# A change to a kernel

A Trainium2 kernel in raw Bass. Each change is traced through the code before it is run; then its result is given, and at the end why.

## The inputs

From the reference program:

~~~python
kernel_name = 'mk_decoder_preln_d2_seqx_r8_2bd516'
~~~

The reference program's inputs, by name, type and shape:

~~~text
x: float32 [16, 128, 128]
ctx_1024: float32 [16, 128, 128]
mask_Bx1xS2_if1: int32 [16, 1, 128]
mask_Bx1xSxS2_if1: int32 [16, 1, 128, 128]
L0_attn_w_ln_z: float32 [128, 128]
L0_attn_b_ln_z: float32 [128]
L0_attn_w_dt: float32 [128, 128]
L0_attn_b_dt: float32 [128]
L0_attn_w_y: float32 [128, 128]
L0_attn_b_y: float32 [128]
L0_attn_w_yact: float32 [128, 128]
L0_attn_b_yact: float32 [128]
L0_attn_h0: float32 [128]
L0_attn_w_fc: float32 [512, 128]
L0_attn_b_fc: float32 [512]
L0_attn_w_fcact: float32 [512, 128]
L0_attn_b_fcact: float32 [512]
L0_attn_w_out: float32 [128, 512]
L0_attn_b_out: float32 [128]
L0_attn_g_sio: float32 [128]
L0_attn_g_ffn: float32 [128]
L0_xattn_Wq: float32 [128, 128]
L0_xattn_bq: float32 [128]
L0_xattn_Wk: float32 [128, 128]
L0_xattn_bk: float32 [128]
L0_xattn_Wv: float32 [128, 128]
L0_xattn_bv: float32 [128]
L0_xattn_Wo: float32 [128, 128]
L0_xattn_bo: float32 [128]
L0_ffn_shared_gate: float32 [256, 128]
L0_ffn_shared_up: float32 [256, 128]
L0_ffn_shared_down: float32 [128, 256]
L0_ffn_gate_w: float32 [8, 128, 256]
L0_ffn_up_w: float32 [8, 128, 256]
L0_ffn_down_w: float32 [8, 256, 128]
L0_ffn_router_w: float32 [8, 128]
L0_ffn_routing_bias: float32 [8]
L1_attn_Wq: float32 [128, 128]
L1_attn_bq: float32 [128]
L1_attn_Wk: float32 [128, 128]
L1_attn_bk: float32 [128]
L1_attn_Wv: float32 [128, 128]
L1_attn_bv: float32 [128]
L1_attn_Wo: float32 [128, 128]
L1_attn_bo: float32 [128]
L1_xattn_Wv: float32 [128, 128]
L1_xattn_Wk: float32 [128, 128]
L1_xattn_Wq: float32 [128, 128]
L1_xattn_Wo: float32 [128, 128]
L1_xattn_bo: float32 [128]
L1_ffn_waff: float32 [8, 128]
L1_ffn_W1: float32 [8, 128, 512]
L1_ffn_b1: float32 [8, 512]
L1_ffn_W2: float32 [8, 512, 128]
L1_ffn_b2: float32 [8, 128]
L1_ffn_affinity_threshold: float32 []
~~~

## The kernel

This version passes the check below. Parts that the changes do not touch are left out, as marked.

~~~python
import concourse.bass as bass
from concourse import mybir
from contextlib import ExitStack, contextmanager
B, S, D, H = 16, 128, 128, 16
DH = D // H
NBLK = 4
GB = B // NBLK
BT = GB * S
NPAIR = NBLK // 2
NSTEP = 8
SB = B // NSTEP
ST = SB * S
# ... lines 13 to 24 left out
HB = B // 2
NT0 = (HB * S * TOPK + E0 * (S - 1)) // S
# ... lines 27 to 30 left out
STAGES = ["ctx", "sio", "ffn", "qp0", "ac0", "po0", "moe0", "qp1", "ac1", "po1", "qp2", "ac2", "po2",
# ... lines 32 to 49 left out
class Chain:
    def __init__(self, eng, sem, settled=None):
        self.eng, self.sem, self.base, self.k, self.settled = eng, sem, 0, 0, settled
    def settle(self):
        self.eng.sem_inc(self.settled, 1)
# ... lines 55 to 59 left out
    def __call__(self, ins, settle=False):
# ... lines 61 to 63 left out
        if settle:
            self.settle()
# ... lines 66 to 73 left out
def program(nc, t):
    f32, bf16, i32 = mybir.dt.float32, mybir.dt.bfloat16, mybir.dt.int32
    ALU, ACT, AX = mybir.AluOpType, mybir.ActivationFunctionType, mybir.AxisListType
    with ExitStack() as ctx:
# ... lines 78 to 85 left out
        x0_scr = [nc.dram_tensor("x0_scr%d" % h, (NT0 * S, D), f32, kind="Internal").ap() for h in range(2)]
# ... lines 87 to 105 left out
        halves = sb("halves", [128, 2, 4 * B])
        eps_tile = sb("eps_tile", [128, GB]); inv_d = sb("inv_d", [128, GB])
        keymask = sb("keymask", [B, S], bf16); one_row = sb("one_row", [H, ST], bf16)
        bn = sb("bn", [128, GB, 6]); mv_b = sb("mv_b", [128, GB, 2]); mv = sb("mv", [128, B, 2]); rstd = sb("rstd", [128, B])
        rr = sb("rr", [128, B]); r2 = sb("r2", [128, B]); ssq = sb("ssq", [128, B])
        ps_a = sb("ps_a", [128, GB]); ps_b = sb("ps_b", [128, GB])
        xn_tm = sb("xn_tm", [128, 2, GB, D]); nT = sb("nT", [128, 2, BT])
        wa = sb("wa", [128, 2, 2 * BT]); wb = sb("wb", [128, 2, 2 * BT])
        f = sb("f", [128, 6, BT])
        parts = sb("parts", [128, 2, NPART, BT], bf16)
        oT = sb("oT", [128, 2, BT])
        stack = sb("stack", [128, 4, H * ST], bf16)
        qflat = [stack[:, 0, :], stack[:, 1, :], wb[:, :, :].rearrange("p a n -> p (a n)").bitcast(bf16)]
        kflat = [stack[:, 2, :], stack[:, 3, :], f[:, 0:4, :].rearrange("p a n -> p (a n)").bitcast(bf16)]
        qst = [x.rearrange("p (h t) -> p h t", h=H) for x in qflat]
        kst = [x.rearrange("p (h t) -> p h t", h=H) for x in kflat]
        v0x = sb("v0x", [128, B, H, VC]); v2x = sb("v2x", [128, B, H, VC])
        vx = [v0x, v0x, v2x]
        attnT = y_tok
        negm = sb("negm", [128, H, SB]); mp = sb("mp", [128, 2, H, SB], bf16); mT = sb("mT", [64, S], bf16)
        rec = sb("rec", [128, H]); o_tok = sb("o_tok", [128, 2, H, DH])
        qn = sb("qn", [128, S]); top8 = sb("top8", [128, 8]); selT = sb("selT", [128, B, H])
        sel = sb("sel", [128, S])
        rl = sb("rl", [128, B, E0]); pr = sb("pr", [128, B, E0])
        pick = sb("pick", [128, 4, B * E0])
        junk = [pick[:, k, :] for k in range(4)]
        top_p = sb("top_p", [128, 2, B]); wts = sb("wts", [128, 2, B]); wsum = sb("wsum", [128, B])
        num = sb("num", [128, B, E1]); aff = sb("aff", [128, B, E1]); oh = sb("oh", [128, B, E1])
        a1 = sb("a1", [128, B, E1]); wn = sb("wn", [128, E1]); own = sb("own", [128, B]); mx = sb("mx", [128, B])
        xnorm = sb("xnorm", [128, B]); asum = sb("asum", [128, 1]); capv = sb("capv", [128, 1])
        negthr = sb("negthr", [128, 1]); rank = sb("rank", [128, B])
        affT = sel; ohT = sb("ohT", [128, S])
        b2s = qn
        step128 = sb("step128", [128, B])
        tile_no = sb("tile_no", [128, NT])
        out_row = sb("out_row", [128, B])
        rt = selT[:, :, :].rearrange("p b h -> p (b h)")
        tot_e, tiles_e, end_e, start_e, base_e = (rt[:, k * E1:(k + 1) * E1] for k in range(5))
        pos, pos_i = rt[:, 48:64], rt[:, 64:80].bitcast(i32)
        te = rt[:, 80:80 + NT + 6]
        pair, pair_i = rt[:, 112:112 + NT + 3], rt[:, 144:144 + NT + 3].bitcast(i32)
        tot_s, cum_s, excl_s, off_s = (f[:, 2, k * S:(k + 1) * S] for k in range(4))
        gb = rl[:, :, :].rearrange("p b e -> p (b e)")[:, 0:E1 * 4]
        hot = [pick[:, k, :].rearrange("p (b e) -> p b e", e=E0) for k in range(2)]
        cand = pick[:, 2, :].rearrange("p (b e) -> p b e", e=E0)
# ... lines 151 to 158 stand in the diff
        xs0 = room[:, 0:2 * NT0 * D].rearrange("p (t d) -> p t d", d=D)
        second = room[:, 2 * NT0 * D:(2 * NT0 + B) * D].rearrange("p (b d) -> p b d", d=D)
        late_nT = f[:, 0:2, :]
        low = stack[:, 0:2, :].rearrange("p a n -> p (a n)").bitcast(f32)
        high = stack[:, 2:4, :].rearrange("p a n -> p (a n)").bitcast(f32)
        b1_bc = low.rearrange("p (e n) -> p e n", e=E1)
        idle_e = high[:, 0:E1 * D].rearrange("p (e d) -> p e d", e=E1)
        xs = high[:, E1 * D:].rearrange("p (t d) -> p t d", t=NT)
        ys = f[:, :, :].rearrange("p k n -> p (k n)").rearrange("p (t d) -> p t d", t=NT)
        mask_i = wa[:, :, :].rearrange("p a n -> p (a n)").bitcast(i32).rearrange("p (b s) -> p b s", b=B)
        km_all = y_tok[:, :, :].rearrange("p b d -> p (b d)").bitcast(i32)
        km_i = wb[0:B, 0, 0:S].bitcast(i32)
        aff_rows = wa[:, :, :].rearrange("p a n -> p (a n)").rearrange("p (b s) -> p b s", b=B)
        v_batch = [f[:, 4, j * 256:j * 256 + (H - 1) * VC + 32] for j in range(2)]
        o_wide = f[:, 5, :]
        ps = ctx.enter_context(nc.psum_tensor("ps", [128, 8, 512], f32))
        T, U = ps[:, 0, :], ps[:, 1, :]
        A = [ps[:, 2, :], ps[:, 3, :]]
        Bk = [ps[:, 4:6, :], ps[:, 6:8, :]]
        BF = [b.rearrange("p a n -> p (a n)") for b in Bk]
        hT = Handoff(sem, "bankT", 1, dict(moe1=NT, ctx=4, sio=8, ffn=8, qp0=4, ac0=40, po0=4, moe0=4, qp1=8, ac1=40,
                                            po1=4, qp2=4, ac2=40, po2=4, aff=4, route=2))
        hU = Handoff(sem, "bankU", 1, dict(ctx=4, sio=4, ac0=16, moe0=2, qp1=2, ac1=16, ac2=16, aff=4, route=3))
        hA = Handoff(sem, "bankA", 2, dict(ctx=8, sio=4, ffn=4, ac0=64, moe0=4, qp1=4, ac1=64, ac2=64, moe1=NT))
        hB = Handoff(sem, "bankB", 2, dict(ctx=4, sio=4, ffn=16, qp0=4, ac0=32, po0=4, moe0=8, qp1=4, ac1=32,
                                           po1=4, qp2=4, ac2=32, po2=4, route=2))
        hXN = Handoff(sem, "xn_tm", 2, dict(ctx=4, sio=4, ffn=4, qp0=4, qp1=4, qp2=4, aff=4, moe1=NT))
        hNT = Handoff(sem, "nT", 2, dict(ctx=4, sio=4, ffn=4, qp0=4, moe0=2, qp1=4, qp2=4, aff=4, moe1=NT))
        hWA = Handoff(sem, "wa", 2, dict(sio=4, ffn=16, ac0=32, moe0=4, ac1=32, ac2=32, moe1=NT))
        hWB = Handoff(sem, "wb", 2, dict(sio=4, ffn=16, moe0=4, moe1=NT))
        hOT = Handoff(sem, "oT", 2, dict(sio=4, ffn=4, po0=4, po1=4, po2=4))
        half = dict(ctx=4, qp0=2, qp1=4, qp2=2)
        hP = [Handoff(sem, "parts%d" % s, 1, half, unit=P_UNIT) for s in range(2)]
        hO = Handoff(sem, "o_tok", 2, dict(ac0=16, ac1=16, ac2=16))
        hFV = [Handoff(sem, "to_split%d" % s, 1, half) for s in range(2)]
        hF45 = Handoff(sem, "f45", 2, dict(sio=4, qp1=4))
        hVB = Handoff(sem, "v_batch", 2, dict(ac0=16, ac1=16, ac2=16))
        hOW = Handoff(sem, "o_wide", 1, dict(ac0=16, ac1=16, ac2=16))
        hG = Handoff(sem, "gelu", 2, dict(moe1=NT))
# ... lines 198 to 203 left out
        dve_chain = sem("dve_chain"); pool_chain = sem("pool_chain"); act_chain = sem("act_chain")
        pool_settled = sem("pool_settled"); dve_settled = sem("dve_settled"); pe_settled = sem("pe_settled")
        stats_done = sem("stats_done"); rstd_done = sem("rstd_done")
# ... lines 207 to 220 left out
        rows_back = [sem("rows_back%d" % n) for n in range(NBLK)]; moe0_done = sem("moe0_done")
# ... lines 222 to 229 left out
        ys_raw = sem("ys_raw"); ys_ready = sem("ys_ready"); ys_stored = sem("ys_stored"); gathered = [sem("gathered%d" % k) for k in range(NBLK)]
        x_done = sem("x_done"); out_stored = sem("out_stored")
        def blk(tile, b, n=GB):
            return tile[:, bass.ts(b, n), :]
# ... lines 234 to 243 left out
        N0 = 2 * NT0
        PER = -(-NT0 // G0)
        def group(k):
            h, lo = k // PER, k % PER * G0
            return h, h * NT0 + lo, min(G0, NT0 - lo)
        def group_of(x):
            h, i = x // NT0, x % NT0
# ... lines 251 to 257 left out
        STAT = {s: 4 * k for k, s in enumerate(["sio", "qp0", "moe0", "qp1", "qp2", "aff"])}
# ... lines 259 to 268 left out
        def split(eng, link, stage, s, u, rope, keys=None):
            v, r, part = f[:, 2 * s, :], f[:, 2 * s + 1, :], parts[:, s]
            eng.wait_ge(hFV[s].filled, hFV[s].at(stage, u))
            link.settle()
            if rope:
                link(eng.tensor_tensor(v, v, r, ALU.add), settle=True)
            if keys is not None:
                link(eng.scalar_tensor_tensor(out=v, in0=keys, scalar=0.0, in1=v, op0=ALU.not_equal, op1=ALU.mult),
                     settle=True)
            eng.wait_ge(hP[s].freed, hP[s].free(stage, u))
            link.settle()
            link(eng.tensor_copy(part[:, 0, :], v), settle=True)
            link(eng.tensor_tensor(r, v, part[:, 0, :], ALU.subtract), settle=True)
            link(eng.tensor_copy(part[:, 1, :], r), settle=True)
            link.release(eng.tensor_tensor(part[:, 2, :], r, part[:, 1, :], ALU.subtract),
                         hP[s].filled, hP[s].at(stage, u), hFV[s].freed)
        block = ctx.enter_context(nc.Block())
        @block.sync
        def _(sp):
# ... lines 288 to 291 left out
            for b in range(NBLK):
# ... lines 293 to 327 left out
            def routed_transfers():
                for h in range(2):
                    sp.wait_ge(slots_scattered[h], 16 * HB * TOPK)
                    for k, (lo, hi) in enumerate(((0, G0), (G0, NT0))):
                        sp.dma_start(xs0[:, h * NT0 + lo:h * NT0 + hi, :],
                                     x0_scr[h][lo * S:hi * S].rearrange("(r p) d -> p r d", p=S))\
                          .then_inc(slots_loaded[h][k], 16)
                for k in range(2 * PER):
                    h, lo, n = group(k)
                    sp.wait_ge(slot_out, lo + n)
                    row = (lo - h * NT0) * S
                    sp.dma_start(x0_scr[h][row:row + n * S].rearrange("(r p) d -> p r d", p=S), xs0[:, lo:lo + n, :])\
                      .then_inc(slots_stored[h], 16)
            def attention_loads(a, queries, keys):
                stage, per = "qp%d" % a, len(queries) + len(keys)
                store_pair(stage, 0, queries, keys)
                if a == 1:
                    sp.wait_ge(moe0_done, 1)
# ... lines 346 to 358 left out
            for i in range(NPAIR):
# ... lines 360 to 378 left out
            for h in range(2):
                sp.dma_start(x0_scr[h].rearrange("(r p) d -> p r d", p=S),
                             sel[:, :].unsqueeze(1).broadcast_to([128, NT0, D])).then_inc(zero0_stored, 16)
            attention_loads(0, [q_scr[0]], [])
            routed_transfers()
            attention_loads(1, [q_scr[1]], [k_scr[1]])
            attention_loads(2, [q_scr[2]], [])
            sp.wait_ge(stack_freed, 3 * NSTEP + 3)
            sp.dma_start(low, t["b1"].rearrange("e n -> (e n)").partition_broadcast(128)).then_inc(b1_loaded, 16)
            sp.wait_ge(xs_scattered, 16 * B)
            for k, (lo, hi) in enumerate(((0, 4), (4, NT))):
                sp.dma_start(xs[:, lo:hi, :], xs_scr[lo * S:hi * S].rearrange("(r p) d -> p r d", p=S))\
                  .then_inc(xs_loaded[k], 16)
            with sp.Fori(0, NT // 2) as i:
                sp.wait_ge(ys_ready, i * 2 + 2)
                sp.dma_start(ys_scr[bass.ts(i, 2 * S)].rearrange("(r p) d -> p r d", p=S), ys[:, bass.ts(i, 2), :])\
                  .then_inc(ys_stored, 16)
            with sp.Fori(0, NBLK) as b:
                sp.wait_ge(x_done, b + 1)
                sp.dma_start(t["out"][bass.ts(b, GB)].rearrange("b t d -> t b d"), blk(x_tok, b)).then_inc(out_stored, 16)
            sp.wait_ge(out_stored, 16 * NBLK)
        @block.gpsimd
        def _(g):
            chain = Chain(g, pool_chain, pool_settled)
            def link(ins):
                chain(ins, settle=True)
            for r in rings:
                g.sem_inc(r.freed, r.depth * r.unit)
            g.sem_inc(stack_freed, 3)
            g.memset(ident[:, :], 0.0)
            g.memset(v0x[:, :, :, :], 1.0)
            g.memset(v2x[:, :, :, :], 1.0).then_inc(zero_ready, 1)
            g.wait_ge(zero_ready, 1)
            link(g.affine_select(out=ident[:, :], in_=ident[:, :], compare_op=ALU.not_equal, fill=1.0, base=0,
                                 pattern=[[-1, 128]], channel_multiplier=1))
            g.memset(halves[:, 0, :], -0.5)
            g.memset(halves[:, 1, :], 0.5)
            g.memset(eps_tile[:, :], LN_EPS)
            g.memset(inv_d[:, :], 1.0 / D)
            g.memset(one_row[:, :], 1.0).then_inc(one_rows, 1)
            g.memset(sel[:, :], 0.0).then_inc(zero_ready, 1)
            g.wait_ge(zero_ready, 2)
            g.wait_ge(w_loaded[0], W_LOADS[0])
# ... lines 422 to 434 stand in the diff
                        split(g, chain, stage, 1, i * per + p, rope)
            def attention(a):
                stage = "ac%d" % a
                g.wait_ge(hF45.freed, hF45.at(stage, 1))
                link(g.memset(f[:, 4:6, :], 0.0))
                g.wait_ge(v0_ready, NBLK if a == 0 else 2 * NBLK)
                g.wait_ge(v2_ready, NBLK)
                with chain.loop(NSTEP, 0) as n:
                    for j in range(2):
                        k = n * 2 + j
                        g.wait_ge(hVB.freed, hVB.at(stage, k))
                        chain.settle()
                        g.tensor_copy(v_batch[j][:, 0:H * VC],
                                      vx[a][:, bass.ds(k, 1), :, :].rearrange("p o h c -> p (o h c)"))\
                         .then_inc(hVB.filled, 1)
            with chain.loop(NBLK, 7) as b:
                q4 = bass.ts(b, GB)
                g.wait_ge(stats_done, b + 1)
                chain.settle()
                link(g.tensor_tensor(ps_a[:, :], mv[:, q4, 1], eps_tile[:, :], ALU.add))
                link(g.tensor_tensor(rstd[:, q4], ps_a[:, :], halves[:, 0, 0:GB], ALU.pow))
                link(g.tensor_tensor(ps_a[:, :], rstd[:, q4], rstd[:, q4], ALU.mult))
                link(g.tensor_tensor(ps_a[:, :], ps_a[:, :], mv[:, q4, 1], ALU.mult))
                link(g.tensor_scalar(ps_a[:, :], ps_a[:, :], RMS_EPS, None, ALU.add))
                link(g.tensor_tensor(ps_b[:, :], ps_a[:, :], halves[:, 0, 0:GB], ALU.pow))
                link(g.tensor_tensor(rr[:, q4], ps_b[:, :], rstd[:, q4], ALU.mult))
                g.sem_inc(rstd_done, 1)
            split_stage("ctx", 2)
            g.memset(ones[:, :], 1.0)
            g.memset(head_cols[:, :], 0.0)
            g.memset(batch_rows[:, :], 1.0)
            g.memset(earlier[:, :], 1.0)
            g.memset(causal[:, :], 0.0)
            g.iota(rev[:, :], [[-1, E1]], base=E1, channel_multiplier=0, allow_small_or_imprecise_dtypes=True)
            g.iota(step128[:, :], [[S, B]], base=0, channel_multiplier=0, allow_small_or_imprecise_dtypes=True)
            g.iota(tile_no[:, :], [[1, NT]], base=0, channel_multiplier=0, allow_small_or_imprecise_dtypes=True)
            g.iota(out_row[:, :], [[S, B]], base=NT * S, channel_multiplier=1, allow_small_or_imprecise_dtypes=True)
            link(g.tensor_copy(identb[:, :], ident[:, :]))
            link(g.affine_select(out=causal[:, :], in_=causal[:, :], compare_op=ALU.is_ge, fill=NEG, base=0,
                                 pattern=[[-1, 128]], channel_multiplier=1))
            link(g.affine_select(out=earlier[:, :], in_=earlier[:, :], compare_op=ALU.is_gt, fill=0.0, base=0,
                                 pattern=[[-1, 128]], channel_multiplier=1))
            link(g.affine_select(out=batch_rows[:, :], in_=batch_rows[:, :], compare_op=ALU.is_ge, fill=0.0, base=0,
                                 pattern=[[-E1, B]], channel_multiplier=1))
            link(g.affine_select(out=batch_rows[:, :], in_=batch_rows[:, :], compare_op=ALU.is_ge, fill=0.0,
                                 base=E1 - 1, pattern=[[E1, B]], channel_multiplier=-1))
            for d in range(DH):
                link(g.affine_select(out=head_cols[:, 7 * H:8 * H], in_=head_cols[:, 7 * H:8 * H],
                                     compare_op=ALU.not_equal, fill=1.0, base=-H * d, pattern=[[-1, H]],
                                     channel_multiplier=1))
            g.sem_inc(consts_ready, 1)
            with chain.loop(NBLK, 4) as b:
                q4 = bass.ts(b, GB)
                g.wait_ge(x1_done, b + 1)
                chain.settle()
                link(g.tensor_tensor(blk(x_tok, b), blk(x_tok, b), blk(y_tok, b), ALU.add))
                g.wait_ge(ssq_done, b * GB + GB)
                chain.settle()
                link(g.tensor_tensor(ps_b[:, :], ssq[:, q4], inv_d[:, :], ALU.mult))
                link(g.tensor_scalar(ps_a[:, :], ps_b[:, :], RMS_EPS, None, ALU.add))
                link(g.tensor_tensor(r2[:, q4], ps_a[:, :], halves[:, 0, 0:GB], ALU.pow))
                g.sem_inc(r2_done, 1)
            stats("qp0")
            split_stage("qp0", 1, True)
            attention(0)
            stats("moe0")
            g.wait_ge(zero0_stored, 32)
            g.wait_ge(pos0_ready, 1)
            for h in range(2):
                for b in range(h * HB, (h + 1) * HB):
                    for k in range(TOPK):
                        g.indirect_dma_start(x0_scr[h], bass.IndirectOffsetOnAxis(ap=pos0_i[:, k * B + b:k * B + b + 1], axis=0),
                                             y_tok[:, b, :], None).then_inc(slots_scattered[h], 16)
# ... lines 508 to 513 stand in the diff
                        g.indirect_dma_start(dst[:, b, :], None, x0_scr[h],
                                             bass.IndirectOffsetOnAxis(ap=pos0_i[:, k * B + b:k * B + b + 1], axis=0))\
# ... lines 516 to 523 stand in the diff
            attention(2)
            stats("aff")
            g.wait_ge(wn_raw, 1)
            g.tensor_tensor(wn[:, :], wn[:, :], halves[:, 1, 0:E1], ALU.pow).then_inc(wn_ready, 1)
            g.wait_ge(ssq_done, 2 * B)
            g.tensor_tensor(xnorm[:, :], ssq[:, :], halves[:, 1, 0:B], ALU.pow).then_inc(xnorm_ready, 1)
            g.wait_ge(pos_ready, 1)
            g.wait_ge(xhat_ready, NBLK)
            g.wait_ge(zero_stored, 32)
            for b in range(B):
                g.indirect_dma_start(xs_scr, bass.IndirectOffsetOnAxis(ap=pos_i[:, b:b + 1], axis=0), y_tok[:, b, :],
                                     None).then_inc(xs_scattered, 16)
            g.wait_ge(te_ready, 1)
            def tile_in(x, p):
                g.wait_ge(hXN.freed, hXN.at("moe1", x))
                chain.settle()
                g.tensor_copy(xn_tm[:, p, 0, :], tile_of(xs, x)).then_inc(hXN.filled, 1)
            def tile_out(x):
                _, e = experts_of(g, x + 3)
                g.wait_ge(ys_raw, x + 1)
                chain.settle()
                y = tile_of(ys, x)
                g.tensor_tensor(y, y, idle_e[:, bass.ds(e, 1), :].rearrange("p o d -> p (o d)"), ALU.subtract)\
                 .then_inc(ys_ready, 1)
            AHEAD = 6
            for x in range(AHEAD):
                if x % 4 == 0:
                    g.wait_ge(xs_loaded[x // 4], 16)
                tile_in(x, x % 2)
            with g.Fori(0, (NT - AHEAD) // 2) as i:
                for p in range(2):
                    tile_in(i * 2 + (AHEAD + p), p)
                    tile_out(i * 2 + p)
            for x in range(NT - AHEAD, NT):
                tile_out(x)
            g.wait_ge(ys_stored, 16 * (NT // 2))
            for b in range(B):
                g.indirect_dma_start(y_tok[:, b, :], None, ys_scr,
                                     bass.IndirectOffsetOnAxis(ap=pos_i[:, b:b + 1], axis=0))\
                 .then_inc(gathered[b // GB], 16)
        @block.scalar
        def _(act):
# ... lines 566 to 585 left out
            with link.loop(NPAIR, 0) as i:
                for p in range(2):
                    transposed("ctx", i, i * 2 + p, p)
                for p in range(2):
                    act.wait_ge(hA.filled, hA.at("ctx", i * 4 + 2 * p + 1))
                    link.release(act.activation(v2x[:, bass.ts(i * 2 + p, GB), :, 0:DH],
# ... lines 592 to 599 left out
            with link.loop(NPAIR, 0) as i:
# ... lines 601 to 622 left out
            with link.loop(NPAIR, 0) as i:
# ... lines 624 to 639 left out
            def query_stage(a):
                stage = "qp%d" % a
                with link.loop(NPAIR, 0) as i:
                    for p in range(2):
                        transposed(stage, i, i * (4 if a == 1 else 2) + p, p)
                    for p in range(2):
                        n = i * 2 + p
                        if a == 0:
                            continue
                        act.wait_ge(hB.filled, hB.at(stage, n))
                        if a == 1:
                            for q, bias in enumerate(("bq1", "bk1")):
                                act.wait_ge(hFV[q].freed, hFV[q].at(stage, n))
                                act.activation(f[:, 2 * q, :], Bk[p][:, q, :], ACT.Identity, bias=col[bias])\
                                   .then_inc(hFV[q].filled, 1)
                            act.wait_ge(hF45.freed, hF45.at(stage, n))
                            link.release(act.activation(f[:, 4 + p, :], Bk[p][:, 0, :], ACT.Abs, bias=col["bq1"]),
                                         hF45.filled, hF45.at(stage, n), hB.freed)
                        else:
                            act.sem_inc(hNT.freed, 1)
                            act.wait_ge(hFV[p].freed, hFV[p].at(stage, i))
                            link.release(act.activation(f[:, 2 * p, :], Bk[p][:, 0, :], ACT.Copy),
                                         hFV[p].filled, hFV[p].at(stage, i), hB.freed)
# ... lines 663 to 702 left out
            def output_stage(a):
                stage = "po%d" % a
                with link.loop(NPAIR, 0) as i:
# ... lines 706 to 711 left out
            query_stage(0)
# ... lines 713 to 718 left out
            for n in range(2, NBLK):
# ... lines 720 to 723 left out
            for n in range(NBLK):
# ... lines 725 to 734 left out
            act.wait_ge(hWA.freed, hWA.at("moe0", NBLK + 1))
# ... lines 736 to 747 left out
            query_stage(1)
            attention(1)
            output_stage(1)
            query_stage(2)
# ... lines 752 to 754 left out
            with link.loop(NPAIR, 0) as i:
                for p in range(2):
# ... lines 757 to 764 left out
                    act.activation(y_tok[:, bass.ts(i * 2 + p, GB), :], xn_tm[:, p], ACT.Copy).then_inc(xhat_ready, 1)
# ... lines 766 to 793 left out
        def _(v):
            link = Chain(v, dve_chain, dve_settled)
            def statistics(b):
                link.settle()
                for j in range(GB):
                    last = v.bn_stats(bn[:, j, :], x_tok[:, bass.ds(b * GB + j, 1), :].rearrange("p o d -> p (o d)"))
                link(last, settle=True)
                for j in range(GB):
                    last = v.bn_aggr(mv_b[:, j, :], bn[:, j, :])
                link(last)
                v.tensor_copy(mv[:, bass.ts(b, GB), :], mv_b[:, :, :]).then_inc(stats_done, 1)
            def normalise(stage, i, p, r=rstd, src=x_tok, sub=True):
                v.wait_ge(hXN.freed, hXN.at(stage, i * 2 + p))
                for j in range(GB):
                    tok = bass.ds(i * 8 + (4 * p + j), 1)
                    x_j = src[:, tok, :].rearrange("p o d -> p (o d)")
                    if sub:
                        last = v.tensor_scalar(xn_tm[:, p, j, :], x_j, mv[:, tok, 0], r[:, tok], ALU.subtract, ALU.mult)
# ... lines 812 to 814 left out
            def ln_wait(stage, i, p):
                v.wait_ge(rstd_done, i * 2 + (STAT[stage] + p + 1))
            v.wait_ge(x_loaded, 16 * NBLK)
            with link.loop(NBLK, 2) as b:
                statistics(b)
# ... lines 820 to 830 left out
            def values(stage, i, p, k, bias, ready):
                v.wait_ge(hA.filled, hA.at(stage, k))
                s = 0 if stage == "ctx" else p
                link.release(v.tensor_tensor(v0x[:, bass.ts(i * 2 + p, GB), :, 0:DH],
# ... lines 835 to 839 left out
            with link.loop(NPAIR, 2 * 5) as i:
                for p in range(2):
                    rope("ctx", i, p, 0, i * 2 + p, "bk0", "bk0s")
                    values("ctx", i, p, i * 4 + 2 * p, bv0, i * 2 + (p + 1))
                    split(v, link, "ctx", 0, i * 2 + p, True, keys=km_all[:, bass.ts(i * 2 + p, BT)])
# ... lines 845 to 848 left out
            with link.loop(NPAIR, 2) as i:
                for p in range(2):
                    ln_wait("sio", i, p)
                    for j in range(GB):
                        tok = bass.ds(i * 8 + (4 * p + j), 1)
                        v.tensor_scalar(y_tok[:, tok, :].rearrange("p o d -> p (o d)"),
                                        x_tok[:, tok, :].rearrange("p o d -> p (o d)"), mv[:, tok, 0], rstd[:, tok],
# ... lines 856 to 862 left out
                    v.wait_ge(hF45.freed, hF45.at("sio", n))
                    for j in range(GB):
                        c = slice(j * S, (j + 1) * S)
                        last = v.tensor_tensor_scan(f[:, 4 + p, c], wb[:, p, c], f[:, p, c], col["h0"],
                                                    ALU.mult, ALU.add)
                    link.release(last, hF45.filled, hF45.at("sio", n), hWA.freed)
                for p in range(2):
                    n = i * 2 + p
                    v.wait_ge(hU.filled, hU.at("sio", n))
                    v.sem_inc(hF45.freed, 1)
                    v.wait_ge(hOT.freed, hOT.at("sio", n))
                    link.release(v.scalar_tensor_tensor(out=oT[:, p, :], in0=U, scalar=col["b_y"], in1=wb[:, p, BT:],
                                                        op0=ALU.add, op1=ALU.mult),
                                 hOT.filled, hOT.at("sio", n), hU.freed, hWB.freed)
                for p in range(2):
                    n = i * 2 + p
                    v.wait_ge(hT.filled, hT.at("sio", i * 4 + (2 + p)))
                    v.sem_inc(hOT.freed, 1)
                    y_b = y_tok[:, bass.ts(n, GB), :].rearrange("p b d -> p (b d)")
                    link.release(v.tensor_tensor(y_b, y_b, T, ALU.add), x1_done, n + 1, hT.freed)
            def add_output(stage, n, k):
                v.wait_ge(hT.filled, hT.at(stage, k))
                v.sem_inc(hOT.freed, 1)
                x_b = x_tok[:, bass.ts(n, GB), :].rearrange("p b d -> p (b d)")
                link.release(v.tensor_tensor(x_b, x_b, T, ALU.add), hT.freed, hT.freed_at(stage, k))
                statistics(n)
            with link.loop(NPAIR, 4) as i:
                for p in range(2):
                    v.wait_ge(r2_done, i * 2 + (p + 1))
                    normalise("ffn", i, p, r=r2, src=y_tok, sub=False)
                for p in range(2):
                    for c in range(4):
                        k = 4 * p + c
                        v.wait_ge(hWA.filled, hWA.at("ffn", i * 8 + k))
                        v.wait_ge(hWB.freed, hWB.at("ffn", i * 8 + k))
                        link.release(v.scalar_tensor_tensor(out=wb[:, k % 2, 0:BT], in0=Bk[k % 2][:, 0, :],
                                                            scalar=col["b_fc%d" % c], in1=wa[:, k % 2, 0:BT],
                                                            op0=ALU.add, op1=ALU.mult),
                                     hWB.filled, hWB.at("ffn", i * 8 + k), hB.freed, hWA.freed)
# ... lines 902 to 909 stand in the diff
                    for p in range(2):
                        if a == 0:
                            rope(stage, i, p, p, i, "bq0", "bq0s")
                            v.sem_inc(hNT.freed, 1)
                            if p == 0:
                                split(v, link, stage, 0, i, True)
                        if a == 1:
                            values(stage, i, p, i * 2 + p, bv1, i * 2 + (NBLK + p + 1))
                            v.sem_inc(hNT.freed, 1)
                            split(v, link, stage, 0, i * 2 + p, False)
                        if a == 2 and p == 0:
                            split(v, link, stage, 0, i, False)
                    if a == 1:
                        v.wait_ge(hU.filled, hU.at(stage, i))
                        v.sem_inc(hF45.freed, 2)
                        v.wait_ge(zero_stored, 32)
                        link(v.tensor_copy(qn[:, :], U[:, 0:S]), settle=True)
                        v.sem_inc(hU.freed, 1)
                        for _ in range(NTOP // 8):
                            link(v.max(top8[:, :], qn[:, :]), settle=True)
                            link(v.match_replace(qn[:, :], top8[:, :], qn[:, :], -1.0), settle=True)
                        link(v.tensor_scalar(sel[:, :], qn[:, :], 0.0, None, ALU.is_lt))
                        v.sem_inc(sel_ready, 1)
                        v.wait_ge(hT.filled, hT.at(stage, i * 4 + 2))
                        link(v.tensor_copy(selT[:, bass.ts(i, 8), :].rearrange("p b h -> p (b h)"), T[:, 0:S]))
                        v.sem_inc(hT.freed, 1)
            def attention(a):
                stage = "ac%d" % a
                def maxima(n, u):
                    j, g4 = u // 4, u % 4
                    v.wait_ge(hA.filled, hA.at(stage, n * 8 + u))
                    v.tensor_reduce(negm[:, g4 * 4:g4 * 4 + 4, j], A[u % 2].rearrange("p (h k) -> p h k", h=4),
                                    AX.X, ALU.max, negate=True).then_inc(hA.freed, 1)
                def m_parts(n):
                    v.wait_ge(hA.freed, hA.freed_at(stage, n * 8 + 7))
                    link(v.tensor_copy(mp[:, 0], negm[:, :, :]))
                    v.tensor_tensor(mp[:, 1], negm[:, :, :], mp[:, 0], ALU.subtract).then_inc(mp_ready, 1)
                def m_store(n, k):
                    v.wait_ge(hT.filled, hT.at(stage, k))
# ... lines 949 to 986 left out
            def output_stage(a):
                stage = "po%d" % a
                with link.loop(NPAIR, 4) as i:
# ... lines 990 to 994 left out
            query_stage(0)
# ... lines 996 to 999 left out
            for n in range(NBLK):
                ln_wait("moe0", n // 2, n % 2)
                for j in range(GB):
                    tok = n * GB + j
                    last = v.tensor_scalar(y_tok[:, tok, :], x_tok[:, tok, :], mv[:, tok, 0:1], rstd[:, tok:tok + 1],
# ... lines 1005 to 1067 left out
            for k, src in enumerate((tot0, cum0)):
                last = v.tensor_reduce(pos0[:, k * B:(k + 1) * B].rearrange("p (h b) -> p h b", h=2), heb(src), AX.X, ALU.add)
            link(last)
            link(v.tensor_copy(pos0_i, pos0))
            v.sem_inc(pos0_ready, 1)
            hte = [128, NT0, E0]
            for h in range(2):
                last = v.tensor_tensor(ended0[:, h * NT0 * E0:(h + 1) * NT0 * E0].rearrange("p (t e) -> p t e", e=E0),
                                       tile_no[:, 0:NT0].unsqueeze(2).broadcast_to(hte),
                                       end_g[:, h * E0:(h + 1) * E0].unsqueeze(1).broadcast_to(hte), ALU.is_ge)
            link(last)
            link(v.tensor_reduce(te0, ended0.rearrange("p (t e) -> p t e", e=E0), AX.X, ALU.add))
            link(v.tensor_scalar(te0, te0, float(E0 - 1), None, ALU.min))
            link(v.tensor_copy(te0_i, te0))
            v.sem_inc(te0_ready, 1)
            shared_hidden(1)
            shared_add(0)
            shared_hidden(2)
            shared_add(1)
            shared_hidden(3)
            shared_add(2)
            shared_add(3)
            def combine(b):
                n = b // GB
                if b % GB == 0:
                    v.wait_ge(rows_back[n], 16 * GB * TOPK)
                for k, src in enumerate((y_tok, second)):
                    link(v.scalar_tensor_tensor(out=x_tok[:, b, :], in0=src[:, b, :], scalar=wts[:, k, b:b + 1],
                                                in1=x_tok[:, b, :], op0=ALU.mult, op1=ALU.add))
            for x in range(N0 + 1):
                if x < N0:
                    v.wait_ge(silu_done, x + 1)
                    v.tensor_tensor(wa[:, x % 2, BT:BT + I0], wa[:, x % 2, 0:I0], A[x % 2][:, I0:2 * I0], ALU.mult)\
                     .then_inc(prod_done, 1)
                if x >= 1:
                    y = x - 1
                    v.wait_ge(prod_T, y + 1)
                    if y >= 2:
                        v.wait_ge(down_done, y - 1)
# ... lines 1107 to 1119 stand in the diff
            attention(2)
            output_stage(2)
            for h in hFV:
                v.wait_ge(h.freed, h.at("aff", 0))
            v.wait_ge(route_pe, 1)
            link(v.tensor_copy(wn[:, :], U[:, 0:E1]))
            v.sem_inc(wn_raw, 1)
            with link.loop(NPAIR, 0) as i:
                for p in range(2):
                    ln_wait("aff", i, p)
                    normalise("aff", i, p)
                for p in range(2):
                    n = i * 2 + p
                    v.wait_ge(hU.filled, hU.at("aff", n))
                    v.sem_inc(hNT.freed, 1)
                    link.release(v.tensor_copy(num[:, bass.ts(n, GB), :].rearrange("p b e -> p (b e)"), U[:, 0:GB * E1]),
                                 num_ready, n + 1, hU.freed)
            v.wait_ge(wn_ready, 1)
            v.wait_ge(xnorm_ready, 1)
            be = [128, B, E1]
            link(v.tensor_tensor(a1[:, :, :], xnorm[:, :].unsqueeze(2).broadcast_to(be),
                                 wn[:, :].unsqueeze(1).broadcast_to(be), ALU.mult))
            link(v.tensor_scalar(a1[:, :, :], a1[:, :, :], 1e-9, None, ALU.add))
            link(v.reciprocal(a1[:, :, :], a1[:, :, :]))
            link(v.tensor_tensor(aff[:, :, :], num[:, :, :], a1[:, :, :], ALU.mult))
            v.tensor_reduce(asum[:, :], aff[:, :, :].rearrange("p b e -> p (b e)"), AX.X, ALU.add).then_inc(asum_ready, 1)
            link(v.tensor_reduce(own[:, :], aff[:, :, :], AX.X, ALU.max))
            own_b = own[:, :].unsqueeze(2).broadcast_to(be)
            link(v.tensor_tensor(oh[:, :, :], aff[:, :, :], own_b, ALU.is_equal))
            link(v.tensor_tensor(oh[:, :, :], oh[:, :, :], rev[:, :].unsqueeze(1).broadcast_to(be), ALU.mult))
            link(v.tensor_reduce(mx[:, :], oh[:, :, :], AX.X, ALU.max))
            link(v.tensor_tensor(oh[:, :, :], oh[:, :, :], mx[:, :].unsqueeze(2).broadcast_to(be), ALU.is_equal))
            v.sem_inc(aff_ready, 1)
            v.wait_ge(hT.filled, hT.at("route", 0))
            link(v.tensor_copy(affT[:, :], T[:, 0:S]))
            v.sem_inc(hT.freed, 1)
            v.wait_ge(hT.filled, hT.at("route", 1))
            link(v.tensor_copy(ohT[:, :], T[:, 0:S]))
# ... lines 1158 to 1164 left out
            for c in range(NBLK):
# ... lines 1166 to 1222 left out
            for n in range(NBLK):
# ... lines 1224 to 1242 left out
            for n in range(NBLK):
# ... lines 1244 to 1247 left out
        def _(pe):
# ... lines 1249 to 1269 left out
            with pe.Fori(0, NPAIR) as i:
# ... lines 1271 to 1285 left out
            with pe.Fori(0, NPAIR) as i:
# ... lines 1287 to 1305 left out
            with pe.Fori(0, NPAIR) as i:
# ... lines 1307 to 1327 left out
            def query_stage(a):
                stage = "qp%d" % a
                all_free(stage, hB)
                with pe.Fori(0, NPAIR) as i:
                    for p in range(2):
                        normalised(stage, i, i * (4 if a == 1 else 2) + p, p)
                    for p in range(2):
                        n = i * 2 + p
                        pe.wait_ge(hNT.filled, hNT.at(stage, n))
                        pe.wait_ge(hB.freed, hB.at(stage, n))
                        names = (("wq0", "wq0s"), ("wq1", "wk1"), ("wq2",))[a]
                        for q, name in enumerate(names):
                            last = mm(Bk[p][:, q, :], w[name][:, :], nT[:, p, :], start=True, stop=True)
                        last.then_inc(hB.filled, 1)
                        if a == 1:
                            pe.wait_ge(hA.freed, hA.at(stage, n))
                            tokens_out(A[p], p, w["wv1"][:, :], D, hA.filled)
                    if a == 1:
                        pe.wait_ge(hU.freed, hU.at(stage, i))
                        for b in range(8):
                            if b % 4 == 0:
                                pe.wait_ge(hF45.filled, hF45.at(stage, i * 2 + b // 4))
                            last = mm(U[:, 0:S], head_cols[:, (7 - b) * H:(15 - b) * H],
                                      f[:, 4 + b // 4, (b % 4) * S:(b % 4 + 1) * S], start=(b == 0), stop=(b == 7))
                        last.then_inc(hU.filled, 1)
                        pe.wait_ge(sel_ready, i + 1)
                        pe.wait_ge(hT.freed, hT.at(stage, i * 4 + 2))
                        tr(T[:, 0:S], sel[:, :], ident[:, :]).then_inc(hT.filled, 1)
                        pe.wait_ge(hT.freed, hT.at(stage, i * 4 + 3))
                        pe.sem_inc(hT.filled, 1)
                        pe.sem_inc(hT.freed, 1)
# ... lines 1359 to 1455 left out
            def output_stage(a):
                stage = "po%d" % a
                all_free(stage, hB)
                with pe.Fori(0, NPAIR) as i:
                    for p in range(2):
# ... lines 1461 to 1463 left out
                        mm(Bk[p][:, 0, :], w["wo%d" % a][:, :],
                           attnT[:, bass.ts(n, GB), :].rearrange("p b t -> p (b t)"), start=True, stop=True)\
# ... lines 1466 to 1470 left out
            query_stage(0)
# ... lines 1472 to 1478 left out
            def router(n):
# ... lines 1480 to 1489 left out
                if n == NBLK - 1:
# ... lines 1491 to 1533 left out
            pe.wait_ge(hT.freed, hT.at("moe0", NBLK))
            pe.wait_ge(hB.freed, hB.at("moe0", 2 * NBLK + 1))
            pe.wait_ge(hA.freed, hA.at("moe0", NBLK + 1))
            slots_in(0)
            chosen = {}
            for x in range(N0 + 2):
                if x < N0:
# ... lines 1541 to 1545 left out
                    chosen[x] = pe.value_load(te0_i[0:1, x:x + 1], min_val=0, max_val=E0 - 1)
# ... lines 1547 to 1567 left out
            query_stage(1)
            attention(1)
            output_stage(1)
            query_stage(2)
# ... lines 1572 to 1577 left out
            with pe.Fori(0, NPAIR) as i:
# ... lines 1579 to 1594 left out
            for c in range(NBLK):
# ... lines 1596 to 1665 left out
    a.update(wz=L0("w_ln_z").T, wdt=L0("w_dt").T, wya=L0("w_yact").T, wy=L0("w_y").T, wfc=L0("w_fc").T,
             wfa=L0("w_fcact").T, wout=L0("w_out").T.reshape(4, 128, D).transpose(1, 0, 2))
    X0, A1, X1 = (lambda n: z["L0_xattn_" + n]), (lambda n: z["L1_attn_" + n]), (lambda n: z["L1_xattn_" + n])
    a.update(wq0=X0("Wq")[:, feat], wq0s=X0("Wq")[:, partner], wk0=X0("Wk")[:, feat], wk0s=X0("Wk")[:, partner],
             wv0=X0("Wv"), wo0=X0("Wo"), wq1=A1("Wq")[:, feat], wk1=A1("Wk")[:, feat], wv1=A1("Wv"), wo1=A1("Wo"),
             wq2=X1("Wq").T[:, feat], wk2=X1("Wk").T[:, feat], wv2=X1("Wv").T, wo2=X1("Wo").T)
    M0, M1 = (lambda n: z["L0_ffn_" + n]), (lambda n: z["L1_ffn_" + n])
    a.update(gate=np.concatenate([M0("shared_gate").T[None], M0("gate_w")]).transpose(1, 0, 2),
             up=np.concatenate([M0("shared_up").T[None], M0("up_w")]).transpose(1, 0, 2),
             down=np.concatenate([M0("shared_down").T[None], M0("down_w")]).reshape(E0 + 1, 2, 128, D)
             .transpose(2, 0, 1, 3),
             router=M0("router_w").T, waff=M1("waff").T, b1=M1("b1"), w1=M1("W1").transpose(1, 0, 2),
             w2=M1("W2").reshape(E1, 4, 128, D).transpose(2, 0, 1, 3),
             b1c=M1("b1").reshape(E1, 4, 128).transpose(2, 0, 1), b2r=M1("b2"))
    a.update(bv0=X0("bv"), bv1=A1("bv"), rbias=M0("routing_bias"), thr=M1("affinity_threshold").reshape(1))
# ... lines 1681 to 1697 left out
~~~

## The check

Each version is built for the chip and then run in the instruction-level simulator with its race detector on. The run must end, and the outputs must be finite and agree with the reference within bounds. A version can fail by a data race, a semaphore race, a deadlock, NaN or inf, wrong values, a read of memory that it has not written, or a refusal by the build. The simulator fills memory that was never written with NaN and refuses most reads of bytes that still belong to an earlier tile. The race detector takes semaphore waits and drains, with what follows from them, as order. Queue order serves between TensorE's matmuls and transposes, except in the row-tile case below; on another engine it does not order a compute instruction's write after an earlier compute instruction's read, whatever the distance. It also counts as data races, when nothing orders them, two engines on one PSUM bank and 32-partition quadrant, reads included; two matmuls from different row tiles of one tiling mode into one bank and quadrant; and two Pool instructions in which different Q7 cores both read or both write the same 16 partitions, the cores being counted from each operand's start partition. A wait on an engine's compute instruction covers its earlier compute instructions. Most reads of SBUF or PSUM bytes last written under another tensor's name are refused, padding included.

## Change 1, to the kernel above

~~~diff
--- before.py
+++ after.py
@@ -151,8 +151,8 @@
         disp0 = pick[:, 3, :]
         r0 = selT[:, :, :].rearrange("p b h -> p (b h)")
         tot_g, tiles_g, end_g, start_g, base_g = (r0[:, k * 2 * E0:(k + 1) * 2 * E0] for k in range(5))
-        pos0, pos0_i = r0[:, 80:112], r0[:, 112:144].bitcast(i32)
-        te0, te0_i = r0[:, 144:144 + 2 * NT0], r0[:, 192:192 + 2 * NT0].bitcast(i32)
+        pos0, pos0_i = r0[:, 80:112], r0[:, 128:160].bitcast(i32)
+        te0, te0_i = r0[:, 160:160 + 2 * NT0], r0[:, 208:208 + 2 * NT0].bitcast(i32)
         tot0, cum0, excl0, off0 = (f[:, 2, k * S:(k + 1) * S] for k in range(4))
         over0, ended0 = f[:, 3, 0:S], f[:, 3, S:S + 2 * NT0 * E0]
         room = stack[:, :, :].rearrange("p a n -> p (a n)").bitcast(f32)
@@ -422,13 +422,15 @@
             link(g.tensor_scalar(negbdt[:, :], col["b_dt"], -1.0, None, ALU.mult))
             link(g.tensor_scalar(negthr[:, :], thr[:, :], -1.0, None, ALU.mult))
             g.sem_inc(consts_ready, 1)
+            def block_stats(s, b):
+                g.wait_ge(stats_done, b + (STAT[s] + 1))
+                chain.settle()
+                link(g.tensor_tensor(ps_a[:, :], mv[:, bass.ts(b, GB), 1], eps_tile[:, :], ALU.add))
+                link(g.tensor_tensor(rstd[:, bass.ts(b, GB)], ps_a[:, :], halves[:, 0, 0:GB], ALU.pow))
+                g.sem_inc(rstd_done, 1)
             def stats(s):
                 with chain.loop(NBLK, 2) as b:
-                    g.wait_ge(stats_done, b + (STAT[s] + 1))
-                    chain.settle()
-                    link(g.tensor_tensor(ps_a[:, :], mv[:, bass.ts(b, GB), 1], eps_tile[:, :], ALU.add))
-                    link(g.tensor_tensor(rstd[:, bass.ts(b, GB)], ps_a[:, :], halves[:, 0, 0:GB], ALU.pow))
-                    g.sem_inc(rstd_done, 1)
+                    block_stats(s, b)
             def split_stage(stage, per, rope=False):
                 with chain.loop(NPAIR, per * (4 if rope else 3)) as i:
                     for p in range(per):
@@ -508,6 +510,9 @@
                     if h == 1:
                         g.wait_ge(slots_scattered[1], 16 * TOPK * (b - HB + 1))
             for h in range(2):
+                if h == 1:
+                    for n in range(2):
+                        block_stats("qp1", n)
                 g.wait_ge(slots_stored[h], 16 * PER)
                 for b in range(h * HB, (h + 1) * HB):
                     for k, dst in enumerate((y_tok, second)):
@@ -516,8 +521,12 @@
                          .then_inc(rows_back[b // GB], 16)
                     if h == 0:
                         g.wait_ge(rows_back[b // GB], 16 * TOPK * (b % GB + 1))
-            stats("qp1")
-            split_stage("qp1", 2)
+            for i in range(NPAIR):
+                if i == 1:
+                    for n in range(2, NBLK):
+                        block_stats("qp1", n)
+                for p in range(2):
+                    split(g, chain, "qp1", 1, i * 2 + p, False)
             attention(1)
             stats("qp2")
             split_stage("qp2", 1)
@@ -902,8 +911,10 @@
                 for p in range(2):
                     add_output("ffn", i * 2 + p, i * 4 + (2 + p))
             def query_stage(a):
-                stage = "qp%d" % a
                 with link.loop(NPAIR, (4, 2 * 3 + SELECT_LINKS, 3)[a]) as i:
+                    query_pair(a, i)
+            def query_pair(a, i):
+                    stage = "qp%d" % a
                     for p in range(2):
                         ln_wait(stage, i, p)
                         normalise(stage, i, p)
@@ -1107,13 +1118,18 @@
                     v.tensor_copy(wb[:, y % 2, 0:I0], Bk[y % 2][:, 0, 0:I0]).then_inc(hid_done, 1)
                 if 0 <= x - (N0 - HB) < HB:
                     combine(x - (N0 - HB))
-            for n in range(NBLK):
-                if n >= 2:
+            for n in range(2):
+                statistics(n)
+            def second_half():
+                for n in range(2, NBLK):
                     for b in range(n * GB, (n + 1) * GB):
                         combine(b)
-                statistics(n)
-            v.sem_inc(moe0_done, 1)
-            query_stage(1)
+                    statistics(n)
+                v.sem_inc(moe0_done, 1)
+            for i in range(NPAIR):
+                query_pair(1, i)
+                if i == 0:
+                    second_half()
             attention(1)
             output_stage(1)
             query_stage(2)
~~~

### Trace

1. The hunks, in order.
 - Aliases: `pos0_i` moves from r0[112:144] to r0[128:160], `te0` to start at 160, `te0_i` to start at 208, all inside `selT`.
 - Pool, `stats`: its body becomes `block_stats(s, b)`, on `ps_a`, `mv`, `rstd`, `stats_done`, `rstd_done`.
 - Pool, gather loop: blocks 0 and 1 of "qp1" statistics go before the h=1 gathers.
 - Pool, qp1: `stats` and `split_stage` become an unrolled pair loop, with blocks 2 and 3 done between pairs.
 - DVE: the loop body of `query_stage` becomes `query_pair(a, i)`.
 - DVE, end of moe0: statistics 0 and 1, then `query_pair(1, 0)`, then `second_half()` (combine 8 to 15, statistics 2 and 3, `moe0_done`), then `query_pair(1, 1)`.

2. Do the moved aliases fit? The slices `tot_g` to `base_g` end at 5*2*E0 and `pos0` begins at 80, which gives E0 = 8. With HB = 8, TOPK = 2 (pos0 spans 32 columns for B = 16) and S = 128, NT0 = (2048 + 1016)//128 = 23, so 2*NT0 = 46. `pos0_i` takes 128:160, `te0` 160:206, `te0_i` 208:254. `selT` has 16*16 = 256 columns. Nothing overlaps and nothing leaves the tensor. All are 4-byte views, so the bitcasts stay aligned. The writers (`link(v.tensor_copy(pos0_i, pos0))`, `link(v.tensor_copy(te0_i, te0))`) and the readers use the names, and `pos0` itself stays at 80:112.

3. Does pair 0 of qp1 overwrite indices that h=1 gathers still read? It writes `selT[:, bass.ts(i, 8), :]` at i = 0, which is columns 0:128. The gathers read single columns of r0[128:160]. The old place, 112:144, would have collided at 112:128; the new one does not. PE's `value_load(te0_i[0:1, x:x + 1])` reads at 208 and above, also outside. In columns 0:128 lie the count tables and `pos0`, DVE work that precedes `pos0_ready` and `te0_ready`, with later links waiting past it.

4. Pair 1 writes selT columns 128:256, over all the index tables. DVE first runs `second_half()`, where `combine(8)` waits rows_back[2] >= 16*4*2 = 128 and `combine(12)` waits rows_back[3] >= 128. Each counts 8 gathers of 16, so the full counts are in and every h=1 gather has landed before pair 1. The Trainium skill's DMA page says only the full increment means that the data landed, and that is what is awaited. PE's value loads come before its own query_stage(1) matmuls, whose `hT.filled` DVE awaits before the selT write.

5. Is `rstd` ready for the right blocks? STAT["qp1"] = 12. `block_stats("qp1", 0)` waits stats_done >= 13 and block 1 waits >= 14; DVE posts these in `statistics(0)` and `statistics(1)`. Pair 0 waits rstd_done >= 13 and >= 14. Block 2 waits 15 and block 3 waits 16, posted in `second_half()`; pair 1 waits 15 and 16. The order of increments on each semaphore is the old order. Pool writes rstd columns 8:16 while DVE can read only 0:8 or wait. `ps_a` reuse between blocks follows a linked pow, which has been awaited.

6. Can Pool, now waiting for statistics before the h=1 gathers, deadlock with the x loop? `statistics(1)` follows x = 0..46. That loop combines 0 to 7 on rows_back[0] and [1], both from h=0 gathers, issued before the new wait. The slots of h=1 come from scatters that Pool issued earlier and from SP's loads in `routed_transfers`, and SP's slot stores wait on `slot_out`, not on Pool's gathers. No printed arrow returns to the h=1 gathers. Closed.

7. Can DVE get through pair 0 before `moe0_done`? It needs parts[0] freed between n = 0 and n = 1. SP's `attention_loads(1)` calls `store_pair(stage, 0, queries, keys)` before `sp.wait_ge(moe0_done, 1)`, so the stores of pair 0 are not behind the new, later increment. They may need parts[1] from Pool; Pool splits n = 0 and 1 after issuing the h=1 gathers, which wait on slots_stored[1] from the same SP before that point and, through `block_stats`, on statistics 0 and 1, which DVE posts before pair 0. Pool's blocks 2 and 3 lie between the pairs, not before split n = 0. The ACT and PE loops are in pair order: PE pair 1 waits on normalise of pair 1, after `second_half()`, with no demand backwards. The body of `store_pair` is left out.

8. One wait in the pair body deserves a question: `v.wait_ge(zero_stored, 32)` now precedes `moe0_done`. If those stores were issued by SP after its moe0_done wait, the run would hang. The issuing lines are left out. The printed SP order puts the zero stores of x0_scr from `sel` before attention_loads(0), but says nothing of the xs_scr ones. It stays a small open risk.

9. Memory that overlaps in time now: h=1 gathers write y_tok[:, 8:16] and `second` batches 8:16. Pair 0 touches x_tok batches 0:8, mv and rstd as reads, xn_tm, nT, f, v0x, parts, qn, top8, sel and selT. `second` lies in `stack` at floats (46+8)*128 to 62*128 = 7936, under 8192. Loads of q and k into `stack` wait for `moe0_done`, still after the last combine. `attnT` (y_tok) is next written in attention(1), also later. `combine(8..15)` writes x_tok 8:16, which pair 0 never reads.

10. Does unrolling break the chains or address forms? `link(...)` outside `loop` is common in the moe0 code, and `statistics(n)` already uses `bass.ds` with an integer. Pool's `split(g, chain, "qp1", 1, i * 2 + p, False)` gives u = 0, 1, 2, 3, as `i * per + p` did. Handoff positions for DVE's split are 0 to 3 as well, and values wait on ready counts 5, 6, 7, 8. `query_stage` keeps its loop for a = 0 and 2, and `stage` is set inside the pair. The counter lines of Chain are left out, but outside a loop each call advances it without a declared count.

11. PSUM: pair 0 uses U, T, A and Bk through the same handoffs. `second_half()` works on SBUF only, so nothing new meets TensorE or ACT on a bank.

12. Forecast. The riskiest new access is the selT write of pair 0 under live gathers, closed by `r0[:, 128:160]`; the overwrite by pair 1 is closed by the rows_back waits. Pair 0's progress is closed by `store_pair` standing ahead of the moe0_done wait. One thing unseen is where zero_stored is raised. No printed line gives a fault, so the version is expected to pass.

Verdict before the run: it passes the check (chance of passing: 80 in 100).

### Result

The version passed the check.

## Why change 1 passed

A near version failed with a data race:

~~~text
RaceCondition: Single-core race (core 0)
WRITE(selT) without proper synchronization with prior op READ(selT) that updates rows_back2 to 16, but this WRITE only waited on rows_back2 >= 0.
Prior Instruction I-1211 :  PL DMACopy out=[dt.float32@y_tok_set+1024:[[2048, 128], [1, 128]]] in=[dt.float32@x0_scr1_set:[[128, 2944], [1, 128]], dt.int32@selT_set+120:[[256, 128], [1, 1]], R[Pool_last_index_1209]] queue=qPoolDynamic mode=Copy oob_is_err=True cce_op=AluOpType.bypass single_packet=False ant_dge_precooked=False  update:S[rows_back2]+=16
[cut]
~~~

From that version to this one:

~~~diff
--- before.py
+++ after.py
@@ -152,6 +152,6 @@
         r0 = selT[:, :, :].rearrange("p b h -> p (b h)")
         tot_g, tiles_g, end_g, start_g, base_g = (r0[:, k * 2 * E0:(k + 1) * 2 * E0] for k in range(5))
-        pos0, pos0_i = r0[:, 80:112], r0[:, 112:144].bitcast(i32)
-        te0, te0_i = r0[:, 144:144 + 2 * NT0], r0[:, 192:192 + 2 * NT0].bitcast(i32)
+        pos0, pos0_i = r0[:, 80:112], r0[:, 128:160].bitcast(i32)
+        te0, te0_i = r0[:, 160:160 + 2 * NT0], r0[:, 208:208 + 2 * NT0].bitcast(i32)
         tot0, cum0, excl0, off0 = (f[:, 2, k * S:(k + 1) * S] for k in range(4))
         over0, ended0 = f[:, 3, 0:S], f[:, 3, S:S + 2 * NT0 * E0]
~~~

The riskiest place is `selT`. Pair 0 of qp1 now runs on DVE ahead of `second_half()`, and it writes `selT[:, bass.ts(i, 8), :]`, columns 0:128 at i = 0. The h=1 gathers may still be reading their indices there: the waits for them, `v.wait_ge(rows_back[n], 16 * GB * TOPK)`, stand inside `combine` and come after pair 0 for n = 2 and 3.

The line that keeps it right is `pos0, pos0_i = r0[:, 80:112], r0[:, 128:160].bitcast(i32)`. Gather k = 0, b = 8 reads column 128 + 8 = 136, outside the write.

In the near version the table began at 112, so that gather read 112 + 8 = 120. Its message names `selT_set+120`, an update of `rows_back2`, and a write that "only waited on rows_back2 >= 0". There columns 120:128 served b = 8 to 15.

Pair 1 does write columns 128:256, over all the moved tables, but it follows `combine(8)` and `combine(12)`, which take the full 128 on `rows_back[2]` and `rows_back[3]`. The deciding rule, from the message, is that a compute instruction's write must be synchronized with an earlier read of the same bytes by a DMA. The DMA skill page adds that only the full increment means completion. The chip was not run.

The trace in hindsight. Step 3 decided it: it named the collision at 112:128 and showed the new place clear; step 4 closed the later overwrite by pair 1. One clause of step 10 rests on left-out lines: that `values` waits on the counts 5 to 8. Its printed wait is `v.wait_ge(hA.filled, hA.at(stage, k))`, and its argument `ready` fits the count it posts on `v0_ready`, for which Pool waits with `2 * NBLK` = 8. The verdict does not rest on it, since the unrolled loop leaves these counts unchanged. The other numbers recount: NT0 = 3064 // 128 = 23, which the message's 2944 = 23 * 128 bears out; `te0_i` 208:254; batches 8 to 15 of `second` at 6912 to 7936 of 8192 floats; x = 38 to 45 combine batches 0 to 7. Steps 7, 8 and 10 rested in part on left-out lines: the body of `store_pair`, the place that raises `zero_stored`, and `Chain`. Step 9's loads of q and k after `moe0_done` did too. The pass settles these doubts for the simulator.

To carry over. When work is moved ahead of a wait, list the columns it writes in tensors that carry aliases, and compare them with the index columns that indirect DMAs still in flight read.
